# A change to a kernel

A Trainium2 kernel in raw Bass. Each change is traced through the code before it is run; then its result is given, and at the end why.

## The inputs

The reference program's inputs, by name, type and shape:

~~~text
x: float32 [3125, 128]
src: int32 [100000]
dst: int32 [100000]
edge_type_200: int32 [100000]
L0_gnn_rel_embed: float32 [200, 128]
L0_gnn_W_r1: float32 [128, 128]
L0_gnn_W_sl1: float32 [128, 128]
L0_gnn_W_el1: float32 [128, 128]
L0_gnn_W_r2: float32 [128, 128]
L0_gnn_W_sl2: float32 [128, 128]
L0_gnn_W_el2: float32 [128, 128]
L1_gnn_Wqk: float32 [128, 128]
L1_gnn_bqk: float32 [128]
L1_gnn_Wv: float32 [128, 128]
L1_gnn_bv: float32 [128]
L1_gnn_Wo: float32 [128, 128]
L1_gnn_bo: float32 [128]
L1_gnn_gamma: float32 [128]
L1_gnn_beta: float32 [128]
~~~

## The kernel

This version passes the check below. Parts that the changes do not touch are left out, as marked.

~~~python
from contextlib import ExitStack
import numpy as np
import concourse.bass as bass
from concourse import mybir
F32 = mybir.dt.float32
F16 = mybir.dt.float16
BF16 = mybir.dt.bfloat16
I32 = mybir.dt.int32
ALU = mybir.AluOpType
ACT = mybir.ActivationFunctionType
AX = mybir.AxisListType
N = 3125
E = 100000
D = 128
RELS = 200
NP = 125
NB = N // NP
TILES = E // NP
RH = 2
RL = RELS // RH
PL = NB + RH
EPS = 1e-5
SLOPE = (1.0 / 8.0 + 1.0 / 3.0) / 2.0
# ... lines 24 to 67 stand in the diff
    flat, counts, work, ident, ident_h = T["counts_flat"], T["counts"], T["work"], T["ident"], T["ident_h"]
# ... lines 69 to 178 stand in the diff
            def link(ins):
                steps[0] += 1
# ... lines 181 to 251 stand in the diff
            for b in range(8):
                pe.matmul(psum[:, b, :], zeros[:, 0:128], zeros, start=True, stop=True)
# ... lines 254 to 365 stand in the diff
    counts, work, small = T["counts"], T["work"], T["small"]
    def sem(name):
        return ctx.enter_context(nc.semaphore("c_" + name))
    P1 = places_of_layers(work)
    rel_parts, wr, ws, rel_f, ones_h = (P1[k] for k in ("rel_parts", "wr", "ws", "rel_f", "ones_h"))
    norm, iso, some = small[:, 0, :], small[:, 1, :], small[:, 2, :]
    at = HN_B
    def place(rows, cols, dt, size):
        nonlocal at
        v = view(work, at, rows, cols, dt)
        at += cols * size
        assert at <= PARTS_B + HN_B
        return v
    node_i, dest_i, type_i = (place(NP, TILES, I32, 4) for _ in range(3))
    node, dest, kind = (v.bitcast(F32) for v in (node_i, dest_i, type_i))
    ramp_i = place(NP, NP, I32, 4)
    ramp = ramp_i.bitcast(F32)
    hot_l = place(NP, NP, F32, 4)
    hot_r = place(NP, NP, F32, 4)
    zeros = place(NP, NP, F32, 4)
    top, bad, one = place(NP, 1, F32, 4), place(NP, 1, F32, 4), place(NP, 1, F32, 4)
    local = ExitStack()
    ps_deg = local.enter_context(nc.psum_tensor("c_deg", [128, 512], F32))
    ps_bad = local.enter_context(nc.psum_tensor("c_bad", [128, 512], F32))
    ps_cnt = local.enter_context(nc.psum_tensor("c_cnt", [128, 512], F32))
    wts, rel_step = T["wts1"], T["rel_step1"]
    ones_set, deg_done, deg_step, root_done, bad_ready, bad_sum, flagged = (
        sem(n) for n in ("ones_set", "deg_done", "deg_step", "root_done", "bad_ready", "bad_sum", "flagged"))
    edges_in, ramp_set, prep, hot, used, block_sum, block_out, again = (
        sem(n) for n in ("edges_in", "ramp_set", "prep", "hot", "used", "block_sum", "block_out", "again"))
    PLANES = ((0, NB, node, NP), (NB, PL, kind, RL))
    with nc.Block() as block:
        @block.sync
        def _(sp):
            sp.dma_start(rel_f, rel_embed.rearrange("(h p) f -> p h f", p=RL)).then_inc(wts, 16)
            sp.dma_start(wr, w_r).then_inc(wts, 16)
            sp.dma_start(ws[:, 0:D], w_sl).then_inc(wts, 16)
            sp.dma_start(ws[:, D:], w_el).then_inc(wts, 16)
            sp.wait_ge(flagged, 1)
            flag = sp.alloc_register("again_sp")
            sp.reg_load(flag, T["flag"][0:1, 0:1])
            with sp.If_ne(flag, 0):
                with nc.allow_non_contiguous_dma("the second path loads the edges one by one"):
                    for t, v in ((node_i, src), (dest_i, dst), (type_i, rel)):
                        sp.dma_start(t, v.rearrange("(t p) -> p t", p=NP)).then_inc(edges_in, 16)
        @block.gpsimd
        def _(pool):
            pool.wait_ge(flagged, 1)
            flag = pool.alloc_register("again_pool")
            pool.reg_load(flag, T["flag"][0:1, 0:1])
            with pool.If_ne(flag, 0):
                pool.iota(ramp_i, pattern=[[1, NP]], base=0, channel_multiplier=0).then_inc(ramp_set, 1)
        def degrees(pe, done):
            for j in range(NB):
                for h in range(RH):
                    last = pe.matmul(ps_deg[0:NP, j:j + 1], counts[0:RL, NB + h, j * NP:(j + 1) * NP], ones_h, start=h == 0, stop=h == RH - 1)
            last.then_inc(done, 1)
        @block.tensor
        def _(pe):
            pe.wait_ge(ones_set, 2)
            degrees(pe, deg_done)
            pe.wait_ge(bad_ready, 1)
            pe.matmul(ps_bad[0:1, 0:1], bad, one, start=True, stop=True).then_inc(bad_sum, 1)
            pe.wait_ge(flagged, 1)
            flag = pe.alloc_register("again_pe")
            pe.reg_load(flag, T["flag"][0:1, 0:1])
            with pe.If_ne(flag, 0):
                pe.wait_ge(prep, 5)
                for p0, p1, keys, rows in PLANES:
                    with pe.Fori(p0, p1) as j:
                        with pe.Fori(0, NB) as c:
                            out = ps_cnt[0:rows, 0:NP]
                            pe.wait_ge(block_out, j * NB + c + 1)
                            pe.matmul(out, zeros[:, 0:rows], zeros, start=True, stop=False)
                            with pe.Fori(1, TILES + 1) as t:
                                pe.wait_ge(hot, (j * NB + c) * TILES + t)
                                pe.matmul(out, hot_l[:, 0:rows], hot_r, start=False, stop=False).then_inc(used, 1)
                            pe.matmul(out, zeros[:, 0:rows], zeros, start=False, stop=True).then_inc(block_sum, 1)
                pe.wait_ge(block_out, PL * NB + 1)
                degrees(pe, again)
        def norms(dve):
            dve.tensor_scalar(iso, ps_deg[0:NP, 0:NB], 0.0, None, ALU.is_equal).then_inc(deg_step, 1)
            dve.tensor_scalar(some, ps_deg[0:NP, 0:NB], 0.0, None, ALU.is_gt).then_inc(deg_step, 1)
            dve.tensor_scalar(norm, ps_deg[0:NP, 0:NB], 1.0, None, ALU.max).then_inc(deg_step, 1)
        @block.scalar
        def _(act):
            act.wait_ge(deg_step, 3)
            act.activation(norm, norm, ACT.Sqrt).then_inc(root_done, 1)
            act.wait_ge(flagged, 1)
            flag = act.alloc_register("again_act")
            act.reg_load(flag, T["flag"][0:1, 0:1])
            with act.If_ne(flag, 0):
                act.wait_ge(deg_step, 7)
                act.activation(norm, norm, ACT.Sqrt).then_inc(root_done, 1)
        @block.vector
        def _(dve):
# ... lines 462 to 465 left out
            dve.tensor_reduce(top, ps_deg[0:NP, 0:NB], AX.X, ALU.max).then_inc(ones_set, 1)
            dve.wait_ge(ones_set, 3)
            dve.scalar_tensor_tensor(bad, top, float(MOST), T["outside"][:, :], ALU.is_ge, ALU.add).then_inc(bad_ready, 1)
            dve.wait_ge(root_done, 1)
            dve.reciprocal(norm, norm).then_inc(deg_step, 1)
            dve.wait_ge(bad_sum, 1)
            dve.tensor_scalar(T["flag"][:, :], ps_bad[0:1, 0:1], 0.0, None, ALU.is_gt).then_inc(flagged, 1)
            dve.wait_ge(wts, 16 * 4)
            for s in range(3):
                dve.tensor_copy(rel_parts[:, :, s, :], rel_f).then_inc(rel_step, 1)
                dve.wait_ge(rel_step, 2 * s + 1)
                dve.tensor_tensor(rel_f, rel_f, rel_parts[:, :, s, :], ALU.subtract).then_inc(rel_step, 1)
                dve.wait_ge(rel_step, 2 * s + 2)
            dve.wait_ge(flagged, 1)
            flag = dve.alloc_register("again_dve")
# ... lines 481 to 510 left out
def places_of_layers(work):
    at = 0
    found = {}
    def place(name, rows, cols, dt, size):
        nonlocal at
        found[name] = view(work, at, rows, cols, dt)
        at += cols * size
        assert at <= WORK
# ... lines 519 to 531 left out
LB = 2
PARTS_B = NB * 3 * D * 2
HN_B = NB * D * 4
def message_layer(nc, ctx, T, layer, w_r, w_sl, w_el, aux):
    counts, work, small, ident, ident_h = T["counts"], T["work"], T["small"], T["ident"], T["ident_h"]
    last_layer = layer == 2
    L = f"l{layer}_"
    def sem(name):
        return ctx.enter_context(nc.semaphore(L + name))
# ... lines 541 to 543 left out
    at = P1["end"]
    def place(rows, cols, dt, size):
        nonlocal at
        v = view(work, at, rows, cols, dt)
        at += cols * size
        assert at <= WORK
        return v
# ... lines 551 to 553 left out
    if last_layer:
# ... lines 555 to 559 left out
        mv = place(NP, LB * 2, F32, 4).rearrange("p (b k) -> p b k", k=2)
        rstd = place(NP, LB, F32, 4)
        mark = place(1, 1, F32, 4)
        power = place(NP, 1, F32, 4)
        power_set = sem("power_set")
        qk_t = hn
    norm, iso, some = small[:, 0, :], small[:, 1, :], small[:, 2, :]
    local = ExitStack()
    def ps(name, shape):
        return local.enter_context(nc.psum_tensor(L + name, shape, F32))
# ... lines 570 to 575 left out
    turned, turned_out, summed, summed_out = sem("turned"), sem("turned_out"), sem("summed"), sem("summed_out")
    self_done, agg_done, el_out, step, chunk_done = sem("self_done"), sem("agg_done"), sem("el_out"), sem("step"), sem("chunk_done")
    x_in, x2_ready, x2_out, h3_ready, h3_out = sem("x_in"), sem("x2_ready"), sem("x2_out"), sem("h3_ready"), sem("h3_out")
    var_done, root_done, h3_turned, h3_t_out, qk_done, qk_out = (sem(n) for n in ("var_done", "root_done", "h3_turned", "h3_t_out", "qk_done", "qk_out"))
    FULL = NB // LB
    with nc.Block() as block:
        @block.sync
        def _(sp):
            if last_layer:
# ... lines 585 to 589 left out
                def chunk(c, nb):
                    known = isinstance(c, int)
                    at, before, this = (v if known else sp.snap(v) for v in (c * (LB * NP), c * 16, c + 1))
                    rows = lambda v: v[bass.ds(at, nb * NP), :].rearrange("(b p) f -> p b f", p=NP)
# ... lines 594 to 608 left out
        def _(pool):
# ... lines 610 to 620 left out
        def _(pe):
            def own(c, nb):
                for b in range(nb):
                    for s in range(3):
# ... lines 625 to 628 left out
                        last = pe.matmul(ps_h[:, b * NP:(b + 1) * NP], lhs, ident_h[0:NP, 0:NP], start=s == 0, stop=s == 2)
                last.then_inc(turned, 1)
            def sums(c, nb, first=False):
                cols = bass.ds(c * (LB * NP), nb * NP)
# ... lines 633 to 637 left out
                for h in range(RH):
                    for s in range(3):
                        last = pe.matmul(ps_g[:, 0:nb * NP], rel_parts[:, h, s, :], counts[0:RL, NB + h, cols], start=False, stop=h == RH - 1 and s == 2)
                last.then_inc(summed, 1)
            def h3_turn(c, nb):
                pe.wait_ge(h3_ready, c + 1)
                for b in range(nb):
                    last = pe.transpose(ps_x[:, b * NP:(b + 1) * NP], xc[:, b, :], ident[0:NP, 0:NP])
# ... lines 646 to 706 left out
            def rows(c, nb):
                act.wait_ge(qk_done, c + 1)
                act.activation(qk_t[:, bass.ds(c * (LB * NP), nb * NP)], ps_q[:, 0:nb * NP], ACT.Identity, bias=bqk).then_inc(qk_out, 1)
# ... lines 710 to 731 left out
                def link(ins):
                    done[0] += 1
                    ins.then_inc(step, 1)
                    dve.wait_ge(step, c * per + done[0])
# ... lines 736 to 780 left out
AB = 4
CLIP = 5.0
def attention(nc, ctx, T, wv, bv, wo, bo, gamma, beta, x2, h3d, out):
    counts, work, small = T["counts"], T["work"], T["small"]
    def sem(name):
        return ctx.enter_context(nc.semaphore("a_" + name))
    at = 0
    def place(rows, cols):
        nonlocal at
        v = view(work, at, rows, cols, F32)
        at += cols * 4
        assert at <= WORK
        return v
    WIDE = AB * NP
# ... lines 795 to 797 left out
    ones, zero, power = place(NP, 1), place(NP, 1), place(NP, 1)
# ... lines 799 to 801 left out
    mv = place(NP, 2 * 2).rearrange("p (b k) -> p b k", k=2)
    rstd = place(NP, 2)
    mark = place(1, 1)
# ... lines 805 to 811 left out
    local = ExitStack()
# ... lines 813 to 818 left out
    n_done, hv_out, v_done, v_out, f_done, inv_step, step = (sem(n) for n in ("n_done", "hv_out", "v_done", "v_out", "f_done", "inv_step", "step"))
# ... lines 820 to 824 left out
    FIRST = (4, 15)
# ... lines 826 to 963 left out
            def take(c, nb):
                act.wait_ge(pv_done, (c + 1) * NB)
                act.copy(hv[:, 0:nb * NP], ps_o[:, 0:nb * NP]).then_inc(hv_out, 1)
# ... lines 967 to 1115 left out
def program(nc, x, src, dst, rel, rel_embed, w_r1, w_sl1, w_el1, w_r2, w_sl2, w_el2, wqk, bqk, wv, bv, wo, bo, gamma, beta, out):
    h_dram = nc.dram_tensor("h_nodes", (NP, NB * D), F32).ap()
    x2 = nc.dram_tensor("x_after_messages", (N, D), F32).ap()
    h3 = nc.dram_tensor("h_attention", (N, D), F32).ap()
    with ExitStack() as ctx:
        def sb(name, shape, dt):
            return ctx.enter_context(nc.sbuf_tensor(name, shape, dt))
        flat = sb("counts", [128, PL * NS], F16)
        T = {"counts_flat": flat, "counts": flat[:, :].rearrange("p (h d) -> p h d", d=NS),
             "work": sb("work", [128, WORK // 4], F32), "ident": sb("ident", [128, 128], F32),
             "ident_h": sb("ident_h", [128, 128], F16), "small": sb("small", [NP, 3, NB], F32), "outside": sb("outside", [NP, 1], F32),
             "flag": sb("flag", [1, 1], I32)}
        T["hn_in"] = [ctx.enter_context(nc.semaphore(f"hn_in{i}")) for i in range(5)]
        build_counts(nc, ctx, T, src, dst, rel, x, h_dram)
        T["wts1"] = ctx.enter_context(nc.semaphore("weights1_in"))
        T["rel_step1"] = ctx.enter_context(nc.semaphore("rel_step"))
# ... lines 1132 to 1137 left out
def kernel(**inputs):
# ... lines 1139 to 1142 left out
    for name in _INS:
        a = np.ascontiguousarray(inputs[name])
        arrays[f"in_{name}"] = a
        args.append(nc.dram_tensor(f"in_{name}", a.shape, mybir.dt.from_np(a.dtype), kind="ExternalInput").ap())
# ... lines 1147 to 1150 left out
~~~

## The check

Each version is built for the chip and then run in the instruction-level simulator with its race detector on. The run must end, and the outputs must be finite and agree with the reference within bounds. A version can fail by a data race, a semaphore race, a deadlock, NaN or inf, wrong values, a read of memory that it has not written, or a refusal by the build. The simulator fills memory that was never written with NaN and refuses most reads of bytes that still belong to an earlier tile.

## Change 1, to the kernel above

~~~diff
--- before.py
+++ after.py
@@ -24,44 +24,67 @@
 WORK = 41840
 ROUND = 1.5 * 2.0**23
 ROWS = 100
-GT = TILES // ROWS
-BT = 2 * GT
-LO = 126
+GT = 4
+RT = TILES // ROWS
+GROUPS = TILES // GT
 PAD = 19
 NS = N + PAD
-REGIONS = ((0, 24, 4, 18, (27,)), (24, 48, 6, 36, (14, 13)), (48, 68, 8, 50, (9, 9, 9)),
-           (68, 92, 10, 64, (7, 7, 7, 6)), (92, 100, 12, 72, (7, 7, 7, 6)))
-KEYS_AT = (24704, 21632, 14976, 17536, 20608)
-RING_END = 40064
+LO = 126
+LINES = ((0, 0), (15, -493), (32, -449), (50, -365))
+BATCHES = (tuple((4, w) for w in (2, 3, 3, 3, 4, 4, 4, 5, 5, 5, 5, 6, 6, 6, 7, 7, 7, 7, 8, 8))
+           + tuple((3, w) for w in (8, 9, 9, 9, 9, 10, 10, 10, 10, 11, 11, 11, 11, 11, 12, 12, 12, 12, 13, 13,
+                                    14, 14, 14, 14, 14, 14, 15, 15, 15, 16, 16, 16, 16, 16, 16, 17, 17, 17, 17, 17)))
+LONG = 20
+WM = BATCHES[-1][1]
+ONE_BANK = 95
+SPANS = (18, 36)
+FIRST = 4
 TAIL = 1844
-X_ROWS = 48
-WM = REGIONS[-1][2]
+X_GROUPS = 96
+def first_group(b):
+    return sum(n for n, _ in BATCHES[:b])
+def width(g):
+    b = 0
+    while first_group(b + 1) <= g:
+        b += 1
+    return BATCHES[b][1]
+def start(g, t):
+    a, b = LINES[t]
+    return max(0, round((2 * a * g + b) / 1024)) if t else 0
+def reach(g):
+    w = width(g)
+    assert all(start(g, t + 1) <= start(g, t) + w for t in range(GT - 1))
+    return start(g, GT - 1) + w
+assert all(reach(g) <= SPANS[g >= ONE_BANK] for g in range(GROUPS))
 def view(base, at, rows, cols, dt):
     size = {F32: 4, I32: 4, F16: 2, BF16: 2}[dt]
     v = base[0:rows, at // 4:(at + cols * size) // 4]
     return v if dt == F32 else v.bitcast(dt)
-def tile_bytes(w):
-    return (2 * LO + NB * w + RH * w) * 2
-def ring_half(work, region, half):
-    w = REGIONS[region][2]
-    at = half * (RING_END - BT * tile_bytes(w))
-    lo = view(work, at, NP, BT * 2 * LO + 2, F16)
-    at += BT * 2 * LO * 2
-    m = view(work, at, NP, BT * NB * w, F16).rearrange("p (t c) -> p t c", t=BT)
-    at += BT * NB * w * 2
-    r = view(work, at, NP, BT * RH * w, F16).rearrange("p (t c) -> p t c", t=BT)
+def one_hot_bytes(b):
+    n, w = BATCHES[b]
+    return n * GT * (2 * LO + (NB * w + w % 2) + RH * w) * 2
+HALF = tuple(max(one_hot_bytes(b) for b in range(len(BATCHES)) if b % 2 == 0 and (b < LONG) == early) for early in (True, False))
+KEYS = max(HALF[b >= LONG] + one_hot_bytes(b) - 16 * GT * first_group(b) for b in range(1, len(BATCHES), 2))
+KEYS = -(-max(KEYS, HALF[1] - 16 * GT * first_group(LONG)) // 16) * 16
+KEYS_END = KEYS + 16 * TILES
+def ring(work, b):
+    n, w = BATCHES[b]
+    tiles = n * GT
+    at = b % 2 * HALF[b >= LONG]
+    assert at + one_hot_bytes(b) <= KEYS + 16 * GT * first_group(b)
+    lo = view(work, at, NP, tiles * 2 * LO + 2, F16)
+    at += tiles * 2 * LO * 2
+    mw = NB * w + w % 2
+    m = view(work, at, NP, tiles * mw, F16).rearrange("p (t c) -> p t c", t=tiles)
+    at += tiles * mw * 2
+    r = view(work, at, NP, tiles * RH * w, F16).rearrange("p (t c) -> p t c", t=tiles)
     return lo, m, r
-def keys_of(work, region):
-    tiles = (REGIONS[region][1] - REGIONS[region][0]) * GT
-    lo = view(work, KEYS_AT[region], NP, tiles * 4, F16).rearrange("p (t k) -> p t k", k=4)
-    mr = view(work, KEYS_AT[region] + 8 * tiles, NP, tiles * 4, F16).rearrange("p (t k) -> p t k", k=4)
-    return lo, mr
-def banks_of(region):
-    h, found = 0, []
-    for i, n in enumerate(REGIONS[region][4]):
-        found.append((i, h, h + n))
-        h += n
-    return found
+def keys_of(work, b, count=1):
+    tiles = BATCHES[b][0] * GT
+    v = view(work, KEYS + 16 * GT * first_group(b), NP, count * tiles * 8, F16).rearrange("p (n a t k) -> p n a t k", n=count, a=2, k=4)
+    return v[:, :, 0], v[:, :, 1]
+def planes_of(g):
+    return ((0, 0, PL),) if g < ONE_BANK else ((0, 0, 14), (1, 14, PL))
 def within(nc, v, most):
     return nc.s_assert_within(v, 0, most, skip_runtime_bounds_check_because="the fields are clamped before they are packed")
 def build_counts(nc, ctx, T, src, dst, rel, x, h_dram):
@@ -69,110 +92,116 @@
     def sem(name):
         return ctx.enter_context(nc.semaphore(name))
     local = ExitStack()
-    psum = local.enter_context(nc.psum_tensor("window", [128, 8, 512], F32))
-    key_ps = psum.rearrange("p (k b) c -> p k (b c)", b=2).rearrange("p k (b c) -> p k b c", c=128)
+    psum = local.enter_context(nc.psum_tensor("sums", [128, 8, 512], F32))
+    key_ps = psum.rearrange("p (k b) c -> p k (b c)", b=2)
     def place(plane, at, rows, cols, dt):
         cells = cols * {F32: 2, I32: 2, F16: 1}[dt]
         v = flat[0:rows, plane * NS + at:plane * NS + at + cells]
         return v if dt == F16 else v.bitcast(dt)
-    edges = [place(5 + a, 100, ROWS, E // ROWS, I32) for a in range(3)]
-    dst_i, src_i, rel_i = edges
-    hi, t1, rh = (place(8 + a, 100, ROWS, E // ROWS, F32) for a in range(3))
-    key16 = [place(11 + k // 2, 100 + 1000 * (k % 2), ROWS, E // ROWS, F16) for k in range(4)]
-    loc = place(13, 100, ROWS, E // ROWS, F16)
-    iota_f = place(14, 100, 128, NB * WM, I32)
-    junk = place(15, 100, ROWS, E // ROWS, F32)
-    eight = [place(16, 100 + 16 * k, ROWS, GT, F32) for k in range(4)]
-    base, dlt, tb, nx = eight
-    shift, fields = (place(16, 200 + 16 * k, ROWS, GT, I32) for k in range(2))
-    words = place(16, 232, ROWS, 2, I32)
-    nxt_i = place(16, 236, ROWS, 1, I32)
-    gb, w_c, room_c, limit_c, nxt = (place(16, 240 + 2 * k, ROWS, 1, F32) for k in range(5))
-    bad = place(16, 260, ROWS, 4, F32)
+    EDGES = E // ROWS
+    dst_i, src_i, rel_i = (place(5 + a, 100, ROWS, EDGES, I32) for a in range(3))
+    hi, t1, rh = (place(8 + a, 100, ROWS, EDGES, F32) for a in range(3))
+    key16 = [place(11 + k // 2, 100 + EDGES * (k % 2), ROWS, EDGES, F16) for k in range(4)]
+    loc = place(13, 100, ROWS, EDGES, F16)
+    iota_f = place(14, 100, 128, NB * WM + WM % 2, I32)
+    junk = place(15, 100, ROWS, EDGES, F32)
     zeros = place(17, 100, 128, 512, F16)
+    small_at = 100
+    def tiny(cols, dt=F32):
+        nonlocal small_at
+        small_at += 2 * cols
+        return place(16, small_at - 2 * cols, ROWS, cols, dt)
+    base, tb, nx, starts = (tiny(RT) for _ in range(4))
+    group_i = tiny(RT, I32)
+    gb, after, room, limit, w_c = (tiny(2) for _ in range(5))
+    words, nxt_i = tiny(2, I32), tiny(1, I32)
+    bad = tiny(1 + 1 + 2 * RT + 2 + 1)
+    by_tile = lambda v: v.rearrange("p (h t) -> p h t", h=2)
+    over = lambda v: v[:, :, None].broadcast_to([ROWS, 2, GT])
     xs = [place(i, TAIL, NP, 5 * D, F32).rearrange("p (j f) -> p j f", f=D) for i in range(5)]
-    gone = [place(7 + i, 2200, NP, 5 * D, F16).rearrange("p (j f) -> p j f", f=D).bitcast(BF16) for i in range(5)]
-    total, minus_mean, square, rstd, shift_x = (place(6, 2200 + 2 * NB * k, NP, NB, F32) for k in range(5))
-    power = place(6, 2200 + 2 * NB * 5, NP, 1, F32)
-    iota_h = view(work, RING_END, NP, NB * WM, F16)
-    places = view(work, RING_END + NB * WM * 2, 1, 2 * ROWS, I32).rearrange("p (r k) -> p r k", k=2)
-    assert RING_END + NB * WM * 2 + 8 * ROWS <= WORK
+    stat = place(6, 2200, NP, NB * 6, F32).rearrange("p (j k) -> p j k", k=6)
+    mv = place(6, 2600, NP, NB * 2, F32).rearrange("p (j k) -> p j k", k=2)
+    rstd, shift_x = (place(7, 2200 + 2 * NB * k, NP, NB, F32) for k in range(2))
+    power, mark = place(7, 2400, NP, 1, F32), place(7, 2402, 1, 1, F32)
+    at = KEYS_END
+    iota_h = view(work, at, NP, NB * WM + WM % 2, F16)
+    at += (NB * WM + WM % 2) * 2
+    carry = view(work, at, 128, 2 * 28, F16).rearrange("p (s h) -> p s h", s=2)
+    at += 4 * 28
+    places = view(work, at, 1, GROUPS, I32)
+    assert at + 4 * GROUPS <= WORK, at + 4 * GROUPS
     hn = places_of_layers(work)["hn"]
     edges_in = [sem(f"edges_in{i}") for i in range(3)]
     next_in, words_in = sem("next_in"), sem("words_in")
-    zeros_set, consts, iota_done, next_set, limits = sem("zeros_set"), sem("consts"), sem("iota_done"), sem("next_set"), sem("limits")
+    zeros_set, consts, iota_done, next_set, tables_done = (sem(n) for n in ("zeros_set", "consts", "iota_done", "next_set", "tables_done"))
+    outside_set, carry_ready = sem("outside_set"), sem("carry_ready")
     prep, words_done, nat_done, turned = sem("prep"), sem("words_done"), sem("nat_done"), sem("turned")
-    first_keys, banks_free, later_keys = sem("first_keys"), sem("banks_free"), sem("later_keys")
+    first_keys, later_keys = sem("first_keys"), sem("later_keys")
     ring_ready, ring_free, summed, put = sem("ring_ready"), sem("ring_free"), sem("summed"), sem("put")
     x_in = [sem(f"x_in{i}") for i in range(5)]
-    sums_done, means_done, squares_done, scales_done, normed = (
-        sem(n) for n in ("sums_done", "means_done", "squares_done", "scales_done", "normed"))
+    stats_done, scales_done, normed = sem("stats_done"), sem("scales_done"), sem("normed")
     pool_step, power_set, h_out = sem("pool_step"), sem("power_set"), sem("h_out")
-    NORM = ((0, 0), (1, 0), (0, 1), (2, 0), (1, 1), (0, 2), (3, 0), (2, 1), (1, 2), (4, 0), (3, 1), (2, 2), (4, 1), (3, 2), (4, 2))
-    NORM_ROW = 8
+    STATS = (5, 8, 11, 14, 17)
+    SCALED = (32, 44, 56, 68, 80)
     with nc.Block() as block:
         @block.sync
         def _(sp):
             sp.dma_start(dst_i, dst.rearrange("(p c) -> p c", p=ROWS)).then_inc(edges_in[0], 16)
-            sp.dma_start(rel_i, rel.rearrange("(p c) -> p c", p=ROWS)).then_inc(edges_in[2], 16)
             sp.wait_ge(next_set, 1)
             with nc.allow_non_contiguous_dma("the first edge of each next row"):
                 sp.dma_start(nxt_i[0:ROWS - 1, :], dst.rearrange("(p c) -> p c", p=ROWS)[1:, 0:1]).then_inc(next_in, 16)
+            sp.dma_start(rel_i, rel.rearrange("(p c) -> p c", p=ROWS)).then_inc(edges_in[2], 16)
             for i in range(5):
                 sp.dma_start(xs[i], x.rearrange("(j p) f -> p j f", p=NP)[:, 5 * i:5 * i + 5, :]).then_inc(x_in[i], 16)
             for i in range(5):
                 sp.wait_ge(normed, 5 * (i + 1))
                 sp.dma_start(h_dram[:, 5 * D * i:5 * D * (i + 1)], xs[i].rearrange("p j f -> p (j f)")).then_inc(h_out, 16)
             sp.wait_ge(h_out, 16 * 5)
-            sp.wait_ge(ring_free, 2 + ROWS // 2 - 1)
+            sp.wait_ge(ring_free, len(BATCHES) - 1)
             for i in range(5):
                 sp.dma_start(hn[0:NP, 5 * D * i:5 * D * (i + 1)], h_dram[:, 5 * D * i:5 * D * (i + 1)]).then_inc(T["hn_in"][i], 16)
         @block.gpsimd
         def _(pool):
-            def by_row(tile, values):
-                pool.memset(tile, values[-1]).then_inc(pool_step, 1)
+            steps = [0]
+            def link(ins):
                 steps[0] += 1
-                for region in range(len(REGIONS) - 2, -1, -1):
-                    pool.wait_ge(pool_step, steps[0])
-                    ins = pool.affine_select(out=tile, in_=tile, compare_op=ALU.is_ge, fill=values[region], base=-REGIONS[region][1],
-                                             pattern=[[0, 1]], channel_multiplier=1)
-                    ins.then_inc(pool_step, 1)
-                    steps[0] += 1
+                ins.then_inc(pool_step, 1)
                 pool.wait_ge(pool_step, steps[0])
-            steps = [0]
+            def by_group(tile, values):
+                link(pool.memset(tile, values[-1][1]))
+                for (_, v), (g, _) in reversed(list(zip(values, values[1:]))):
+                    link(pool.affine_select(out=tile, in_=tile, compare_op=ALU.is_ge, fill=float(v), base=-g,
+                                            pattern=[[1, 2]], channel_multiplier=2))
             pool.memset(zeros, 0.0).then_inc(zeros_set, 1)
             pool.memset(nxt_i, N - 1).then_inc(next_set, 1)
-            last = float(N + PAD - REGIONS[-1][3])
-            by_row(limit_c, [float(TAIL - REGIONS[1][3])] * 2 + [last] * 3)
-            by_row(room_c, [float(r[3] - r[2]) for r in REGIONS])
-            by_row(w_c, [float(r[2]) for r in REGIONS])
-            for k, s in enumerate((0, 12, 18, 24, 0, 6, 12, 18)):
-                pool.memset(shift[:, k:k + 1], s).then_inc(limits, 1)
-            pool.iota(iota_f, pattern=[[1, NB * WM]], base=0, channel_multiplier=0).then_inc(iota_done, 1)
+            link(pool.iota(group_i, pattern=[[1, 2], [0, GT]], base=0, channel_multiplier=2))
+            link(pool.tensor_copy(nx, group_i))
+            for t, (a, b) in enumerate(LINES):
+                link(pool.tensor_scalar(by_tile(starts)[:, :, t], by_tile(nx)[:, :, t], a / 512, b / 1024, ALU.mult, ALU.add))
+            link(pool.tensor_scalar(starts, starts, ROUND, -ROUND, ALU.add, ALU.add))
+            link(pool.tensor_scalar(starts, starts, 0.0, None, ALU.max))
+            by_group(limit, [(0, float(TAIL - SPANS[1])), (X_GROUPS, float(N + PAD - SPANS[1]))])
+            by_group(room, [(0, float(SPANS[0] - 1)), (ONE_BANK, float(SPANS[1] - 1))])
+            widths = [(first_group(b), float(w)) for b, (_, w) in enumerate(BATCHES) if b == 0 or w != BATCHES[b - 1][1]]
+            by_group(w_c, widths)
+            pool.memset(power, -0.5).then_inc(tables_done, 1)
+            pool.iota(iota_f, pattern=[[1, NB * WM + WM % 2]], base=0, channel_multiplier=0).then_inc(iota_done, 1)
+            pool.memset(ident_h[:, :], 0.0).then_inc(consts, 1)
             pool.memset(ident[:, :], 0.0).then_inc(consts, 1)
-            pool.memset(ident_h[:, :], 0.0).then_inc(consts, 1)
             pool.wait_ge(consts, 2)
             for m in (ident_h, ident):
                 pool.affine_select(out=m[:, :], in_=m[:, :], compare_op=ALU.not_equal, fill=1.0, base=0,
                                    pattern=[[-1, 128]], channel_multiplier=1).then_inc(consts, 1)
-            pool.memset(T["outside"][:, :], 0.0).then_inc(ring_free, 2)
-            pool.memset(counts[:, :, 0:1], 0.0).then_inc(put, 4)
-            pool.memset(power, -0.5).then_inc(power_set, 1)
-            pool.wait_ge(power_set, 1)
-            def link(ins):
-                steps[0] += 1
-                ins.then_inc(pool_step, 1)
-                pool.wait_ge(pool_step, steps[0])
-            for i, phase in NORM:
+            pool.memset(carry[:, 0, :], 0.0).then_inc(carry_ready, 1)
+            pool.memset(T["outside"][:, :], 0.0).then_inc(outside_set, 1)
+            pool.wait_ge(tables_done, 1)
+            for i in range(5):
                 v = slice(5 * i, 5 * i + 5)
-                if phase == 0:
-                    pool.wait_ge(sums_done, i + 1)
-                    pool.tensor_scalar(minus_mean[:, v], total[:, v], -1.0 / D, None, ALU.mult).then_inc(means_done, 1)
-                if phase == 1:
-                    pool.wait_ge(squares_done, i + 1)
-                    link(pool.tensor_scalar(square[:, v], square[:, v], 1.0 / D, EPS, ALU.mult, ALU.add))
-                    link(pool.tensor_tensor(rstd[:, v], square[:, v], power.broadcast_to([NP, 5]), ALU.pow))
-                    pool.tensor_tensor(shift_x[:, v], minus_mean[:, v], rstd[:, v], ALU.mult).then_inc(scales_done, 1)
+                pool.wait_ge(stats_done, 5 * (i + 1))
+                link(pool.tensor_scalar(rstd[:, v], mv[:, v, 1], EPS, None, ALU.add))
+                link(pool.tensor_tensor(rstd[:, v], rstd[:, v], power.broadcast_to([NP, 5]), ALU.pow))
+                link(pool.tensor_tensor(shift_x[:, v], mv[:, v, 0], rstd[:, v], ALU.mult))
+                pool.tensor_scalar(shift_x[:, v], shift_x[:, v], -1.0, None, ALU.mult).then_inc(scales_done, 1)
         @block.vector
         def _(dve):
             steps = [0]
@@ -181,71 +210,88 @@
                 ins.then_inc(prep, 1)
                 dve.wait_ge(prep, steps[0])
             tiles = lambda v: v.rearrange("p (t c) -> p t c", c=NP)
-            dve.wait_ge(iota_done, 1)
-            dve.tensor_copy(iota_h, iota_f[0:NP, :])
+            halves = lambda v, h: v[:, h * EDGES // 2:(h + 1) * EDGES // 2]
             dve.wait_ge(edges_in[0], 16)
             link(dve.tensor_copy(base, tiles(dst_i)[:, :, 0]))
-            dve.wait_ge(limits, GT)
-            link(dve.tensor_scalar(gb, base[:, 0:1], limit_c, None, ALU.min))
-            link(dve.tensor_scalar(dlt, base, gb, room_c, ALU.subtract, ALU.min))
-            link(dve.tensor_scalar(dlt, dlt, 0.0, None, ALU.max))
-            link(dve.tensor_scalar(tb, dlt, gb, None, ALU.add))
-            link(dve.tensor_copy(fields, dlt))
-            link(dve.tensor_copy(fields[:, 0:1], gb))
-            link(dve.tensor_tensor(fields, fields, shift, ALU.logical_shift_left))
-            pair = fields.rearrange("p (a b) -> p a b", a=2)
-            link(dve.tensor_tensor(pair[:, :, 0:2], pair[:, :, 0:2], pair[:, :, 2:4], ALU.bitwise_or))
-            dve.tensor_tensor(words, pair[:, :, 0], pair[:, :, 1], ALU.bitwise_or).then_inc(words_done, 1)
-            link(dve.tensor_tensor(tiles(loc), tiles(dst_i), tb[:, :, None].broadcast_to([ROWS, GT, NP]), ALU.subtract))
+            dve.wait_ge(tables_done, 1)
+            link(dve.tensor_tensor(gb, by_tile(base)[:, :, 0], limit, ALU.min))
+            link(dve.tensor_tensor(by_tile(tb), by_tile(starts), over(gb), ALU.add))
+            dve.wait_ge(next_in, 16)
+            link(dve.tensor_copy(after[:, 0:1], gb[:, 1:2]))
+            link(dve.tensor_copy(after[:, 1:2], nxt_i))
+            link(dve.tensor_tensor(after, after, gb, ALU.subtract))
+            link(dve.tensor_tensor(after, after, room, ALU.min))
+            link(dve.tensor_scalar(after, after, 0.0, None, ALU.max))
+            dve.scalar_tensor_tensor(words, after, 4096.0, gb, ALU.mult, ALU.add).then_inc(words_done, 1)
+            link(dve.tensor_tensor(tiles(loc), tiles(dst_i), tb[:, :, None].broadcast_to([ROWS, RT, NP]), ALU.subtract))
             dve.wait_ge(edges_in[1], 16)
             link(dve.tensor_scalar(t1, src_i, float(-(NP // 2)), 1.0 / NP, ALU.add, ALU.mult))
             link(dve.tensor_scalar(hi, t1, ROUND, -ROUND, ALU.add, ALU.add))
             dve.scalar_tensor_tensor(key16[0], hi, float(-NP), src_i, ALU.mult, ALU.add).then_inc(nat_done, 1)
-            dve.scalar_tensor_tensor(key16[1], hi, w_c, loc, ALU.mult, ALU.add).then_inc(nat_done, 1)
+            for h in range(2):
+                last = dve.scalar_tensor_tensor(halves(key16[1], h), halves(hi, h), w_c[:, h:h + 1], halves(loc, h), ALU.mult, ALU.add)
+            last.then_inc(nat_done, 1)
             dve.wait_ge(edges_in[2], 16)
             link(dve.tensor_scalar(rh, rel_i, float(RL), None, ALU.is_ge))
             dve.scalar_tensor_tensor(key16[2], rh, float(-RL), rel_i, ALU.mult, ALU.add).then_inc(nat_done, 1)
-            dve.scalar_tensor_tensor(key16[3], rh, w_c, loc, ALU.mult, ALU.add).then_inc(nat_done, 1)
-            link(dve.scalar_tensor_tensor(junk[:, 1:], dst_i[:, 1:], 0.0, dst_i[:, :-1], ALU.add, ALU.is_lt))
-            link(dve.tensor_reduce(bad[:, 0:1], junk[:, 1:], AX.X, ALU.max))
-            dve.wait_ge(next_in, 16)
-            link(dve.tensor_copy(nx[:, 0:GT - 1], base[:, 1:]))
-            link(dve.tensor_copy(nx[:, GT - 1:], nxt_i))
-            link(dve.tensor_scalar(bad[:, 1:2], dst_i[:, E // ROWS - 1:], nx[:, GT - 1:], None, ALU.is_gt))
-            link(dve.tensor_tensor(nx, nx, tb, ALU.subtract))
-            link(dve.tensor_scalar(nx, nx, w_c, None, ALU.is_ge))
-            link(dve.tensor_reduce(bad[:, 2:3], nx, AX.X, ALU.max))
-            link(dve.tensor_scalar(bad[:, 3:4], base[:, 0:1], limit_c, None, ALU.is_gt))
-            link(dve.tensor_scalar(junk[0:1, 0:1], base[0:1, 0:1], 0.0, None, ALU.is_gt))
-            link(dve.tensor_tensor(bad[0:1, 3:4], bad[0:1, 3:4], junk[0:1, 0:1], ALU.add))
-            dve.wait_ge(ring_free, 1)
-            link(dve.tensor_reduce(T["outside"][0:ROWS, :], bad, AX.X, ALU.add))
-            first = REGIONS[0][1]
-            for k in range(2):
-                dve.wait_ge(turned, 2 * k + 1)
-                key = keys_of(work, 0)[0][:, :, 2 * k:2 * k + 2].rearrange("p (r b) k -> p b r k", b=GT)
-                dve.tensor_copy(key, key_ps[0:NP, 2 * k, :, 0:first, None].broadcast_to([NP, GT, first, 2])).then_inc(first_keys, 1)
-            dve.wait_ge(first_keys, 4)
-            for region, (r0, r1, w, wg, _) in enumerate(REGIONS):
-                if region:
-                    dve.wait_ge(later_keys, 16)
-                    dve.wait_ge(ring_ready, r0 // 2)
-                key_lo, key_mr = keys_of(work, region)
-                with dve.Fori(0, (r1 - r0) // 4) as it:
-                    for half in range(2):
-                        lo, m, r = ring_half(work, region, half)
-                        dve.wait_ge(ring_free, it * 2 + (r0 // 2 + half + 1))
-                        t0 = it * (2 * BT) + half * BT
-                        kl = key_lo[:, bass.ds(t0, BT), :].rearrange("p t (k two) -> p (t k) two", two=2)
-                        dve.tensor_tensor(lo[:, 0:BT * 2 * LO].rearrange("p (t c two) -> p t c two", c=LO // 2, two=2),
-                                          iota_h[:, None, 0:LO].rearrange("p o (c two) -> p o c two", two=2).broadcast_to([NP, 2 * BT, LO // 2, 2]),
-                                          kl[:, :, None, :].broadcast_to([NP, 2 * BT, LO // 2, 2]), ALU.is_equal)
-                        for k, out, n in ((0, m, NB * w), (1, r, RH * w)):
-                            key = key_mr[:, bass.ds(t0, BT), None, 2 * k:2 * k + 2]
-                            last = dve.tensor_tensor(out.rearrange("p t (c two) -> p t c two", two=2),
-                                                     iota_h[:, None, 0:n].rearrange("p o (c two) -> p o c two", two=2).broadcast_to([NP, BT, n // 2, 2]),
-                                                     key.broadcast_to([NP, BT, n // 2, 2]), ALU.is_equal)
-                        last.then_inc(ring_ready, 1)
+            for h in range(2):
+                last = dve.scalar_tensor_tensor(halves(key16[3], h), halves(rh, h), w_c[:, h:h + 1], halves(loc, h), ALU.mult, ALU.add)
+            last.then_inc(nat_done, 1)
+            dve.wait_ge(iota_done, 1)
+            dve.tensor_copy(iota_h, iota_f[0:NP, :])
+            def take_first(k):
+                n = FIRST * BATCHES[0][0] * GT
+                dve.wait_ge(turned, k + 1)
+                dve.tensor_copy(keys_of(work, 0, FIRST)[k % 2][:, :, :, k // 2 * 2:k // 2 * 2 + 2],
+                                key_ps[0:NP, k, 0:n].rearrange("p (n t) -> p n t", n=FIRST)[:, :, :, None].broadcast_to([NP, FIRST, n // FIRST, 2])
+                                ).then_inc(first_keys, 1)
+            take_first(0)
+            take_first(2)
+            def checks():
+                link(dve.scalar_tensor_tensor(junk[:, 1:], dst_i[:, 1:], 0.0, dst_i[:, :-1], ALU.add, ALU.is_lt))
+                link(dve.tensor_reduce(bad[:, 0:1], junk[:, 1:], AX.X, ALU.max))
+                link(dve.tensor_copy(nx[:, 0:RT - 1], base[:, 1:]))
+                link(dve.tensor_copy(nx[:, RT - 1:], nxt_i))
+                link(dve.tensor_scalar(bad[:, 1:2], dst_i[:, EDGES - 1:], nx[:, RT - 1:], None, ALU.is_gt))
+                link(dve.tensor_tensor(nx, nx, tb, ALU.subtract))
+                link(dve.tensor_tensor(by_tile(bad[:, 2:2 + RT]), by_tile(nx), over(w_c), ALU.is_ge))
+                link(dve.tensor_tensor(bad[:, 2 + RT:2 + 2 * RT], base, tb, ALU.is_lt))
+                link(dve.tensor_tensor(bad[:, 2 + 2 * RT:4 + 2 * RT], by_tile(base)[:, :, 0], limit, ALU.is_gt))
+                link(dve.memset(bad[:, 4 + 2 * RT:], 0.0))
+                link(dve.tensor_scalar(bad[0:1, 4 + 2 * RT:], base[0:1, 0:1], 0.0, None, ALU.is_gt))
+                dve.wait_ge(outside_set, 1)
+                dve.tensor_reduce(T["outside"][0:ROWS, :], bad, AX.X, ALU.max)
+            def statistics(i):
+                dve.wait_ge(x_in[i], 16)
+                for j in range(5 * i, 5 * i + 5):
+                    last = dve.bn_stats(stat[:, j, :], xs[i][:, j - 5 * i, :])
+                link(last)
+                dve.tensor_copy(mark, stat[0:1, 5 * i, 0:1])
+                for j in range(5 * i, 5 * i + 5):
+                    dve.bn_aggr(mv[:, j, :], stat[:, j, :]).then_inc(stats_done, 1)
+            for b, (n, w) in enumerate(BATCHES):
+                if b == 0:
+                    dve.wait_ge(first_keys, 4)
+                if b == FIRST:
+                    dve.wait_ge(later_keys, 12)
+                if b > 1:
+                    dve.wait_ge(ring_free, b - 1)
+                    dve.wait_ge(ring_ready, b - 1)
+                lo, m, r = ring(work, b)
+                t = n * GT
+                key_lo, key_mr = (v[:, 0] for v in keys_of(work, b))
+                dve.tensor_tensor(lo[:, 0:t * 2 * LO].rearrange("p (t c two) -> p t c two", c=LO // 2, two=2),
+                                  iota_h[:, None, 0:LO].rearrange("p o (c two) -> p o c two", two=2).broadcast_to([NP, 2 * t, LO // 2, 2]),
+                                  key_lo.rearrange("p t (k two) -> p (t k) two", two=2)[:, :, None, :].broadcast_to([NP, 2 * t, LO // 2, 2]), ALU.is_equal)
+                for k, out, c in ((0, m, NB * w + w % 2), (1, r, RH * w)):
+                    last = dve.tensor_tensor(out.rearrange("p t (c two) -> p t c two", two=2),
+                                             iota_h[:, None, 0:c].rearrange("p o (c two) -> p o c two", two=2).broadcast_to([NP, t, c // 2, 2]),
+                                             key_mr[:, :, None, 2 * k:2 * k + 2].broadcast_to([NP, t, c // 2, 2]), ALU.is_equal)
+                last.then_inc(ring_ready, 1)
+                if b == 2:
+                    checks()
+                if b in STATS:
+                    statistics(STATS.index(b))
         @block.tensor
         def _(pe):
             pe.wait_ge(zeros_set, 1)
@@ -254,112 +300,88 @@
             pe.wait_ge(consts, 4)
             for k in range(4):
                 pe.wait_ge(nat_done, k + 1)
-                for b in range(GT):
-                    last = pe.matmul(key_ps[0:NP, k, b, 0:ROWS], key16[k][:, b * NP:(b + 1) * NP], ident_h[0:ROWS, 0:ROWS], start=True, stop=True)
+                out = key_ps[0:NP, k, :].rearrange("p (r t) -> p r t", t=RT)
+                for t in range(RT):
+                    for r0, r1 in ((0, 64), (64, ROWS)):
+                        last = pe.matmul(out[:, r0:r1, t], key16[k][:, t * NP:(t + 1) * NP], ident_h[0:ROWS, r0:r1], start=True, stop=True)
                 last.then_inc(turned, 1)
-            regs = [pe.alloc_register(f"place{k}") for k in range(8)]
-            pe.wait_ge(words_in, 16)
-            pe.wait_ge(banks_free, 2)
-            for region, (r0, r1, w, wg, _) in enumerate(REGIONS):
-                if region == 1:
-                    pe.wait_ge(later_keys, 16)
-                with pe.Fori(0, (r1 - r0) // 4) as it:
-                    pe.reg_load(regs, places[0:1, bass.ds(it * 4 + r0, 4), :])
-                    for half in range(2):
-                        lo, m, r = ring_half(work, region, half)
-                        pe.wait_ge(ring_ready, it * 2 + (r0 // 2 + half + 1))
-                        for g in range(2):
-                            q = 2 * half + g
-                            top = (1 << 30) - 1
-                            v0, v1 = (pe.snap(x, donate=True, min_val=0, max_val=top) for x in regs[2 * q:2 * q + 2])
-                            at0 = within(nc, v0 & 4095, N + PAD - wg)
-                            pe.wait_ge(put, it * 8 + 2 * (r0 + q + 1))
-                            for t in range(GT):
-                                k = g * GT + t
-                                if t:
-                                    v, s = (v0, 6 + 6 * t) if t < 4 else (v1, 6 * (t - 4))
-                                    d0 = bass.ds(within(nc, (v >> s) & 63 if s else v & 63, wg - w), w)
-                                else:
-                                    d0 = slice(0, w)
-                                for i, h0, h1 in banks_of(region):
-                                    win = psum[:, 4 * g + i, 0:(h1 - h0) * wg].rearrange("p (h d) -> p h d", d=wg)
-                                    n = min(h1, NB) - h0
-                                    pe.matmul(win[:, 0:n, d0], lo[:, k * 2 * LO:k * 2 * LO + 128],
-                                              m[:, k, h0 * w:(h0 + n) * w].rearrange("p (h d) -> p h d", d=w),
-                                              start=t == 0, stop=False, skip_group_check=True)
-                                last = pe.matmul(win[:, n:, d0], lo[:, (2 * k + 1) * LO:(2 * k + 1) * LO + 128],
-                                                 r[:, k, :].rearrange("p (h d) -> p h d", d=w), start=False, stop=False, skip_group_check=True)
-                            if g:
-                                last.then_inc(ring_free, 1)
-                            pe.wait_ge(put, it * 8 + 2 * (r0 + q + 2))
-                            for i, h0, h1 in banks_of(region):
-                                win = psum[:, 4 * g + i, 0:(h1 - h0) * wg].rearrange("p (h d) -> p h d", d=wg)
-                                last = pe.matmul(win[:, :, 0:1], ident_h[:, :], counts[:, h0:h1, bass.ds(at0, 1)],
-                                                 start=False, stop=True, skip_group_check=True)
-                            last.then_inc(summed, 1)
+            for b, (n, w) in enumerate(BATCHES):
+                lo, m, r = ring(work, b)
+                pe.wait_ge(ring_ready, b + 1)
+                for q in range(n):
+                    g = first_group(b) + q
+                    if g < 4:
+                        pe.wait_ge(later_keys, 3 * (g + 1))
+                    else:
+                        pe.wait_ge(put, 2 * (g - 3))
+                    span = SPANS[g >= ONE_BANK]
+                    wins = [(psum[:, 2 * (g % 4) + i, 0:(h1 - h0) * span].rearrange("p (h d) -> p h d", d=span), h0, h1) for i, h0, h1 in planes_of(g)]
+                    for t in range(GT):
+                        k = q * GT + t
+                        cols = slice(start(g, t), start(g, t) + w)
+                        for win, h0, h1 in wins:
+                            c = min(h1, NB) - h0
+                            pe.matmul(win[:, 0:c, cols], lo[:, k * 2 * LO:k * 2 * LO + 128],
+                                      m[:, k, h0 * w:(h0 + c) * w].rearrange("p (h d) -> p h d", d=w), start=t == 0, stop=False, skip_group_check=True)
+                        last = pe.matmul(win[:, c:, cols], lo[:, (2 * k + 1) * LO:(2 * k + 1) * LO + 128],
+                                         r[:, k, :].rearrange("p (h d) -> p h d", d=w), start=False, stop=False, skip_group_check=True)
+                    if q == n - 1:
+                        last.then_inc(ring_free, 1)
+                    pe.wait_ge(carry_ready, g + 1)
+                    for win, h0, h1 in wins:
+                        last = pe.matmul(win[:, :, 0:1], ident_h[:, :], carry[:, g % 2, h0:h1, None], start=False, stop=True, skip_group_check=True)
+                    last.then_inc(summed, 1)
         @block.scalar
         def _(act):
             act.dma_start(src_i, src.rearrange("(p c) -> p c", p=ROWS)).then_inc(edges_in[1], 16)
             act.wait_ge(words_done, 1)
-            act.dma_start(places.rearrange("o r k -> o (r k)"), words).then_inc(words_in, 16)
-            def take_key(k, region):
-                r0, r1 = REGIONS[region][:2]
-                out = keys_of(work, region)[k % 2][:, :, k // 2 * 2:k // 2 * 2 + 2].rearrange("p (r b) k -> p b r k", b=GT)
-                return act.copy(out, key_ps[0:NP, k, :, r0:r1, None].broadcast_to([NP, GT, r1 - r0, 2]))
+            act.dma_start(places, words).then_inc(words_in, 16)
+            def take(k, b, count, done):
+                t = BATCHES[b][0] * GT
+                t0 = GT * first_group(b)
+                act.copy(keys_of(work, b, count)[k % 2][:, :, :, k // 2 * 2:k // 2 * 2 + 2],
+                         key_ps[0:NP, k, t0:t0 + count * t].rearrange("p (n t) -> p n t", n=count)[:, :, :, None].broadcast_to([NP, count, t, 2])
+                         ).then_inc(done, 1)
             for k in (1, 3):
                 act.wait_ge(turned, k + 1)
-                take_key(k, 0).then_inc(first_keys, 1)
+                take(k, 0, FIRST, first_keys)
             act.wait_ge(first_keys, 4)
-            for k in (0, 2, 1, 3):
-                for region in range(1, len(REGIONS)):
-                    ins = take_key(k, region)
-                    ins.then_inc(later_keys, 1)
-                if k % 2 == 0:
-                    act.wait_ge(later_keys, (k // 2 + 1) * (len(REGIONS) - 1))
-                    act.nop().then_inc(banks_free, 1)
-            def norm(i, phase, blocks):
-                if blocks[0] == 0:
-                    act.wait_ge((x_in[i], means_done, scales_done)[phase], (16, i + 1, i + 1)[phase])
-                for b in blocks:
-                    j = slice(5 * i + b, 5 * i + b + 1)
-                    if phase == 0:
-                        last = act.activation(xs[i][:, b, :], xs[i][:, b, :], ACT.Copy, accum_out=total[:, j])
-                    if phase == 1:
-                        last = act.activation(gone[i][:, b, :], xs[i][:, b, :], ACT.Square, bias=minus_mean[:, j], accum_out=square[:, j])
-                    if phase == 2:
-                        act.activation(xs[i][:, b, :], xs[i][:, b, :], ACT.Relu, bias=shift_x[:, j], scale=rstd[:, j]).then_inc(normed, 1)
-                if phase < 2 and blocks[-1] == 4:
-                    last.then_inc((sums_done, squares_done)[phase], 1)
-            def drain(region, g, at0):
-                wg, per = REGIONS[region][3:5]
-                n = per[0]
-                wide = per.count(n)
-                for b, k, h in ((0, wide, n), (wide, 1, per[-1])):
-                    if b == 0 or wide < len(per):
-                        out = counts[:, b * n:b * n + k * h, bass.ds(at0, wg)].rearrange("p (b h) d -> p b h d", b=k)
-                        win = psum[:, 4 * g + b:4 * g + b + k, 0:h * wg].rearrange("p b (h d) -> p b h d", d=wg)
-                        act.copy(out, win).then_inc(put, 1 if wide < len(per) else 2)
-            regs = [act.alloc_register(f"start{k}") for k in range(4)]
+            for k in range(4):
+                take(k, FIRST, LONG - FIRST, later_keys)
+                take(k, LONG, 16, later_keys)
+                take(k, LONG + 16, len(BATCHES) - LONG - 16, later_keys)
             act.wait_ge(words_in, 16)
-            def rows(region, row):
-                act.reg_load(regs, places[0:1, bass.ds(row, 4), 0:1])
-                for q in range(4):
-                    word = act.snap(regs[q], min_val=0, max_val=(1 << 30) - 1)
-                    at0 = within(nc, word & 4095, N + PAD - REGIONS[region][3])
-                    act.wait_ge(summed, row + (q + 1))
-                    drain(region, q % 2, at0)
-                    if isinstance(row, int) and NORM_ROW <= row + q < NORM_ROW + 2 * len(NORM):
-                        n, part = divmod(row + q - NORM_ROW, 2)
-                        norm(*NORM[n], ((0, 1, 2), (3, 4))[part])
-            for region, (r0, r1, w, wg, _) in enumerate(REGIONS):
-                if r1 <= X_ROWS:
-                    for row in range(r0, r1, 4):
-                        rows(region, row)
-                else:
-                    if r0 == X_ROWS:
-                        act.wait_ge(h_out, 16 * 5)
-                    with act.Fori(0, (r1 - r0) // 4) as it:
-                        rows(region, act.snap(it * 4 + r0))
+            CHUNK = 20
+            for g in range(GROUPS):
+                if g % CHUNK == 0:
+                    regs = [act.alloc_register(f"place{g + k}") for k in range(CHUNK)]
+                    act.reg_load(regs, places[0:1, g:g + CHUNK])
+                span = SPANS[g >= ONE_BANK]
+                word = act.snap(regs[g % CHUNK], donate=True, min_val=0, max_val=SPANS[1] * 4096 + 4095)
+                at0 = within(nc, word & 4095, N + PAD - SPANS[1])
+                step = within(nc, word >> 12, span - 1)
+                buf = psum[:, 2 * (g % 4):2 * (g % 4) + 2, :]
+                if g == X_GROUPS:
+                    act.wait_ge(h_out, 16 * 5)
+                act.wait_ge(summed, g + 1)
+                if g + 1 < GROUPS:
+                    slot = carry[:, (g + 1) % 2, :]
+                    if g < ONE_BANK:
+                        act.copy(slot[:, 0:PL, None], buf[:, 0, 0:PL * span].rearrange("p (h d) -> p h d", d=span)[:, :, bass.ds(step, 1)]).then_inc(carry_ready, 1)
+                    else:
+                        act.copy(slot.rearrange("p (b h) -> p b h", b=2)[:, :, :, None],
+                                 buf[:, :, 0:14 * span].rearrange("p b (h d) -> p b h d", d=span)[:, :, :, bass.ds(step, 1)]).then_inc(carry_ready, 1)
+                c = reach(g)
+                for i, h0, h1 in planes_of(g):
+                    act.copy(counts[:, h0:h1, bass.ds(at0, c)], buf[:, i, 0:(h1 - h0) * span].rearrange("p (h d) -> p h d", d=span)[:, :, 0:c]
+                             ).then_inc(put, 2 if g < ONE_BANK else 1)
+                for i, first in enumerate(SCALED):
+                    if first <= g < first + 5:
+                        j = g - first
+                        if j == 0:
+                            act.wait_ge(scales_done, i + 1)
+                        v = slice(5 * i + j, 5 * i + j + 1)
+                        act.activation(xs[i][:, j, :], xs[i][:, j, :], ACT.Relu, bias=shift_x[:, v], scale=rstd[:, v]).then_inc(normed, 1)
     local.close()
 MOST = 2048
 def check_counts(nc, ctx, T, src, dst, rel, rel_embed, w_r, w_sl, w_el):
~~~

### Trace

1. The hunks in order.
- Constants: `REGIONS` gives way to `BATCHES` (60), `GT=4`, `RT=8`, `GROUPS=200`, `LINES`, `SPANS=(18,36)`, `ONE_BANK=95`, `KEYS`; new `ring`, `keys_of`, `planes_of`.
- `build_counts` places: new `tiny` tables, `stat`, `mv`, `mark`, `carry`, flat `places`; `gone`, `total`, `square` go.
- SP: the `rel_i` load moves; the last wait becomes `ring_free >= 59`.
- Pool: tables per group, `carry_ready`, `outside_set`, `tables_done`; scale computation from `mv`.
- DVE: words of step and start, `take_first`, `checks`, `statistics`, static batches.
- PE: keys turned into r-major order, four PSUM buffers of two banks, carry matmul.
- ACT: three later key copies per key, a static drain loop, 20 registers per chunk.

2. Batches. 20 batches of 4 groups give 80, 40 of 3 give 120: 200 groups, 800 tiles. `HALF[0]` is b=18: 16*(252+200+16)*2 = 14976. `HALF[1]` is w=17: 12*(252+426+34)*2 = 17088. The odd batches: b=1 gives 14976+10688-256 = 25408; b=7 gives 14976+12416-1792 = 25600; b=19 gives 25088; b=59 gives 21568. `KEYS` is 25600 and `KEYS_END` 38400. Adding iota 852, carry 112 and places 800 gives 40164, under 41840.

3. Does `reach` hold? g=94: start 9, width 9, 18. g=199: starts 0, 5, 12, 19, width 17, 36. One bank takes 27*18 = 486 columns; two take 14*36 = 504. Both asserts hold.

4. Scratch. Planes 5 to 15 use cells 100..2100. `stat` ends at 2500, `mv` spans 2600..2700, `power` is at 2400, `mark` at 2402. `xs` spans 1844..3124 of 3144. No two overlap.

5. Key turn. `out[:, r0:r1, t]` sits at column 8r+t: rows 0..63 end at 511, rows 64..99 lie at 512..799. No matmul crosses a bank. Each is a single `start=True`, so cleared bits harm nothing. `ident_h` is closed by `pe.wait_ge(consts, 4)`.

6. Key copies. DVE takes k=0,2 and ACT k=1,3 in distinct banks; ACT then waits `first_keys >= 4`, which also implies all turns. Later copies cover 64..320, 320..512 and 512..800. Group 0 overwrites bank 0 after `later_keys >= 3`, group 3 after 12. ACT is a strict FIFO, so the counts identify the keys. DVE waits for 12 before batch 4, and the first four batches use the first 64 tiles.

7. `iota_h` is copied after `iota_done`, without an increment of its own. The following `take_first` copies increment `first_keys`, and batch 0 waits for 4. The DVE order closes this read.

8. Ring. Batch b waits `ring_free >= b-1`, which frees batches 0..b-2. b=20 writes 0..11232 while b=19 lives from 14976. b=21 at 17088 overlaps b=19 and waits for 20. The last two columns of each batch's last `lo` read fall into `m` of the same batch, written before `ring_ready`.

9. Can the ring overwrite keys still being read? b=7 ends at 27392, covering batch 6's keys at 27136..27392; b=1 ends at 25664, 64 bytes into batch 0's keys, without any wait. Both are reads by an earlier DVE instruction against a later DVE write. The Trainium skill's Vector engine page says that the next op does not start until the pipe empties, and names as unsafe only a read of fresh results. Keys of b and later are protected by the assert in `ring`. This is an in-order write after read; it remains a risk if the detector counts it.

10. PSUM buffers. Group g uses banks 2(g%4), +1. For g=4 the wait is `put >= 2`; g=99 waits for 192, both copies of group 95 included. One-bank groups add 2 at the drain, after the carry copy on the same queue. PE and ACT never share a bank.

11. Accumulation. t=0 clears the bank in each window, later tiles overwrite where the bit is clear and add where set, as the PSUM page of the Trainium skill states. Starts are contiguous, so columns 0..reach-1 are all written. The drain reads `0:c` only.

12. Does the carry read stale columns? `step` is next base minus this base. `nx - tb >= w` on the last tile raises `outside`, so an unflagged step is below `reach`. For g≥95 the copy reads plane 27, never summed; those columns 468..503 of the odd bank were zeroed by the first 512-wide matmuls, and `carry[..., 27]` is not used by `h0:h1`.

13. Carry semaphore. Pool adds 1; ACT adds after `summed >= 1`, which needs PE past its wait for 1. Slot (g+1)%2 was last read by the carry matmul of g-1, before `summed` g. No other increment can meet the wait.

14. Drains. ACT writes `counts` windows that overlap between g and g+1. The old order went through `put` on PE; now PE waits only for `carry_ready`, incremented before the drain of g. Is that a race? Both writes are ACT instructions in FIFO order, with the next carry copy between them. Values: the later one holds the carried column and must win, which program order gives. PE no longer reads `counts`. Again the question is only the detector's view of same-engine writes.

15. Scratch against drains. `checks` precede `ring_ready` 4, so groups from 12 follow them. The windows of the first twelve groups have reach of a few columns; a dst above 100 there would also break the width checks. Columns from 1844 are closed by limit 1808 below group 96 and `act.wait_ge(h_out, 16 * 5)` at 96.

16. Tables. `by_group` fills descending thresholds, so the smallest group bound wins last. `starts` equals (2ag+b)/1024, rounded to even as Python does. Words reach 35*4096+3108, exact in fp32.

17. Normalisation. `statistics` runs after b=5..17; the last scale wait is at g=80, batch 17 ends at group 71, so no cycle. `link(last)` orders `bn_aggr`, `stats_done` orders Pool, `scales_done` orders ACT. `outside_set` guards the reduce.

18. SP. `ring_free >= 59` frees batch 58 at 0..17088; `HN_B` is 12800 and batch 59 starts at 17088. The exact place of `hn` is in unprinted lines.

19. Registers. 20 are allocated ten times, each snapped with `donate=True`; the former PE code also donated. The limit is not stated in the Trainium skill.

20. Weighing. No certain fault appears. The riskiest new accesses are the overlapping ACT drains, closed by the FIFO queue, and the ring tail over the previous batch's keys, closed by the DVE's order. If it fails, a same-engine race report is likeliest, then register exhaustion. The forecast is a pass.

Verdict before the run: it passes the check (chance of passing: 66 in 100).

### Result

The version failed with a data race.

~~~text
RaceCondition: Single-core race (core 0)
WRITE(work) without proper synchronization with prior op READ(work) which is DVE instruction #23, but this WRITE is only synchronized with DVE instructions through #22.
Prior Instruction I-271 : DVE TensorTensor wait:S[first_keys]>=4 out=[dt.float16@work_set:[[20920, 125], [1, 4032]]] in=[dt.float16@work_set+19200:[[20920, 125], [0, 32], [1, 126]], dt.float16@work_set+12800:[[20920, 125], [2, 32], [0, 63], [1, 2]]] op=AluOpType.is_equal 
Current Instruction I-276 : DVE TensorTensor out=[dt.float16@work_set+12736:[[20920, 125], [1, 96]]] in=[dt.float16@work_set+19200:[[20920, 125], [0, 16], [1, 6]], dt.float16@work_set+12994:[[20920, 125], [4, 16], [0, 3], [1, 2]]] op=AluOpType.is_equal  update:S[ring_ready]++1
~~~

## Trying a fix

Step 9 found this: I-276, batch 1's `r`, writes 12736..12831, over batch 0's low keys at 12800 read by I-271, DVE #23. Batch b must await `ring_ready >= b`, covering b=7 too. Step 14's overlapping ACT drains need the same kind of wait, on `put`.

~~~diff
--- before.py
+++ after.py
@@ -277,5 +277,6 @@
                 if b > 1:
                     dve.wait_ge(ring_free, b - 1)
-                    dve.wait_ge(ring_ready, b - 1)
+                if b > 0:
+                    dve.wait_ge(ring_ready, b)
                 lo, m, r = ring(work, b)
                 t = n * GT
@@ -372,4 +373,6 @@
                         act.copy(slot.rearrange("p (b h) -> p b h", b=2)[:, :, :, None],
                                  buf[:, :, 0:14 * span].rearrange("p b (h d) -> p b h d", d=span)[:, :, :, bass.ds(step, 1)]).then_inc(carry_ready, 1)
+                if g > 0:
+                    act.wait_ge(put, 2 * g)
                 c = reach(g)
                 for i, h0, h1 in planes_of(g):
~~~

Batches 0 to b-1 have added exactly b to `ring_ready`, so every earlier key read is complete before batch b writes. Groups 0 to g-1 have added exactly 2g to `put`, also past group 95, so overlapping drains are ordered. Both waits look back on their own queue and cannot deadlock. The remaining risk is a later fault hidden by this early stop: scratch under the drains, the handover to `hn`, or a wrong value in the new tables. Chance of passing: 77 in 100.

The patched version passed the check.

The pass bears out the cause and rules out a deadlock. The waits cure the race but add more order than needed: "must await" is too strong, since batches 1, 7 and 11 alone reach their predecessor's keys, and a larger `KEYS` would do. The other batches wait for the one before without need. The ACT wait was not tested alone, so its need is unproven; the patched version was not run on a chip.

## Why change 1 failed

The deciding rule comes from the message: a write over bytes that an earlier compute instruction of the same engine read needs a wait or an explicit drain that covers the reader. The assert in `ring` keeps batch b off its own keys and later ones, but not off batch b-1's. Before the change, `KEYS_AT` placed the keys by region, and each region after the first began with waits on `later_keys` and `ring_ready`, which covered the earlier regions' compares.

On a chip this pair likely does no harm. VectorE is strict FIFO by the Trainium skill's TensorE page, and batch 0's `m` and `r` and batch 1's `lo` and `m` run between the two. The same-engine hazard that the Vector engine page measures is a read after write, which one intervening op removed. Not run on a chip.

The trace in hindsight. Step 9 found the very bytes, "b=1 ends at 25664, 64 bytes into batch 0's keys, without any wait", then closed them with the next op not starting "until the pipe empties". It took queue order as order for the race detector, and left out that page's caution that an op which is not held starts earlier. Its list also misses batch 11, which ends at 28224, 64 bytes past the start of batch 10's keys at 28160. The printed code pointed the other way: `link` waits after dependent DVE steps, and `dve.wait_ge(ring_ready, b - 1)` orders DVE against its own earlier batches.

Step 14 made the same assumption for the overlapping `counts` drains on ACT. In the failing version no printed wait orders the drain of g after the drain of g-1, so a second report there was likely, though no run showed it. The patched version adds `act.wait_ge(put, 2 * g)`. In the kernel before the change, PE's waits on `put` ordered the windows before `summed` released ACT. Step 20 named the same-engine report as the likeliest failure but ranked it below a pass.

To carry over. When a change packs a ring against data that it consumes, compute the byte overlap with the operands of every earlier batch that no wait covers yet. Where they overlap, move them apart or add a semaphore wait that covers the reader, even when reader and writer share one engine. Queue order alone did not satisfy this checker.
